# A change to a kernel

A Trainium2 kernel in raw Bass. Each change is traced through the code before it is run; then its result is given, and at the end why.

## The inputs

From the reference program:

~~~python
kernel_name = 'mk_adj_preln_d2_adj_r2_819f32'
~~~

The reference program's inputs, by name, type and shape:

~~~text
x: float32 [3327, 256]
adj: float32 [3327, 3327]
L0_gnn_W1: float32 [256, 64]
L0_gnn_W2: float32 [64, 64]
L0_gnn_W3: float32 [256, 64]
L0_gnn_U1: float32 [2, 256, 256]
L0_gnn_U2: float32 [2, 256, 256]
L0_gnn_U3: float32 [2, 256, 256]
L0_gnn_gamma: float32 [256]
L0_gnn_beta: float32 [256]
L1_gnn_weight: float32 [256, 256]
L1_gnn_bias: float32 [256]
L1_gnn_node_w: float32 [256, 1]
L1_gnn_edge_w: float32 [256, 256]
~~~

## The kernel

This version passes the check below. Parts that the changes do not touch are left out, as marked.

~~~python
from contextlib import ExitStack
import numpy as np
import concourse.bass as bass
from concourse import mybir
ALU = mybir.AluOpType
ACT = mybir.ActivationFunctionType
F32 = mybir.dt.float32
F16 = mybir.dt.float16
BF16 = mybir.dt.bfloat16
I8 = mybir.dt.int8
AX = mybir.AxisListType
P = 128
N = 3327
NT = -(-N // P)
NPAD = NT * P
D = 256
DA = 64
KC = D // P
HALF = NT // 2
CH = 512
NCH = -(-N // CH)
NPAIR = NT // 2
GRP = 4
NGRP = -(-NT // GRP)
EPS = 1e-5
P_NUC = 0.9
NEG_BIG = -9000000000000000.0
BISECT = 19
LOG_STEP = 8.0
LEAST = 0.9 * (1 - P_NUC) / N
HROW = D + 1 + NT
TRIPLES = -(-NT // 3)
BEATS = 2 * BISECT + 2
MARGIN = 2.0 ** -19
PIECES = (0, 7, 14, 20, 26)
NPIECE = len(PIECES) - 1
class Own:
    def __init__(self, eng, sem):
        self.eng, self.sem, self.base, self.n = eng, sem, 0, 0
    def start(self, base):
        self.base, self.n = base, 0
    def link(self, ins):
        self.n += 1
# ... lines 44 to 49 left out
def program(nc, x, adjT, adjR, W1T, W2, W3, U1, U2, U3, gamma, beta, weight, bias, node_w, edge_w, ident_in, out):
    with ExitStack() as ctx:
        def scratch(name, shape):
            return nc.dram_tensor(name, shape, F32, kind="Internal").ap()
# ... lines 54 to 59 left out
        psum = [ctx.enter_context(nc.psum_tensor(f"bank{b}", [P, CH], F32)) for b in range(8)]
        def sb_in(stack):
            return lambda name, shape, dt: stack.enter_context(nc.sbuf_tensor(name, shape, dt))
        def sem_in(stack):
            held = []
            def sem(name):
                held.append(stack.enter_context(nc.semaphore(name)))
                return held[-1]
# ... lines 68 to 70 left out
                    def _(pool):
                        for s in held:
                            pool.sem_clear(s)
# ... lines 74 to 103 left out
def phase_h(nc, sem_in, psum, sb_in, env):
# ... lines 105 to 107 left out
    BATCH = (0, 2, 6, 10, 14, 18, 22, 26)
    NB = len(BATCH) - 1
    psW, psX, psK = psum[0], psum[1:4], psum[4:8]
    with ExitStack() as c:
# ... lines 112 to 122 left out
        S = {n: sem("h_" + n) for n in (
# ... lines 124 to 177 left out
            def low_parts(t):
                cols = slice(t * P, (t + 1) * P)
                dve.wait_ge(S["k_high"], t + 1)
                dve.wait_ge(S["q_high"], t + 1)
                nc.vector.tensor_tensor(kl2[:, cols], psK[t % 4][:, 0:P], kh2[:, cols], ALU.subtract)
                nc.vector.tensor_tensor(qs[DA:P, cols], psK[t % 4][DA:P, P:2 * P], q16[DA:P, t % 4, :], ALU.subtract).then_inc(S["qk_low"], 1)
# ... lines 184 to 193 left out
        def _(act):
# ... lines 195 to 198 left out
            def columns(t):
                act.wait_ge(S["xt_done"], t + 1)
                if t >= 2:
                    act.wait_ge(S["qk_done"], t - 1)
                nc.scalar.activation(xT[:, t % 2], psX[t % 3][:, 0:D].rearrange("p (c n) -> p c n", c=KC), ACT.Copy).then_inc(S["xt_ready"], 1)
            def high_parts(t):
                act.wait_ge(S["qk_done"], t + 1)
                nc.scalar.activation(kh2[:, t * P:(t + 1) * P], psK[t % 4][:, 0:P], ACT.Copy).then_inc(S["k_high"], 1)
                if t >= 4:
                    act.wait_ge(S["qk_low"], t - 3)
                    act.wait_ge(S["q_kept"], t - 3)
                nc.scalar.activation(q16[:, t % 4, :], psK[t % 4][:, P:2 * P], ACT.Copy).then_inc(S["q_high"], 1)
            act.wait_ge(S["w12_done"], 1)
            for half in range(2):
                nc.scalar.activation(wq2[:, :, half * DA:(half + 1) * DA],
                                     psW[:, 0:KC * DA].rearrange("p (c n) -> p c n", c=KC), ACT.Copy).then_inc(S["w12_ready"], 1)
            for t in range(NT + 3):
                if t < NT:
# ... lines 217 to 222 left out
        def _(pe):
            def turn(t):
                pe.wait_ge(S["h_ready"], t + 1)
                if t >= 3:
                    pe.wait_ge(S["xt_ready"], t - 2)
                for k in range(KC):
                    last = nc.tensor.transpose(psX[t % 3][:, k * P:(k + 1) * P], hb[:, t, k * P:(k + 1) * P], ident[:])
                last.then_inc(S["xt_done"], 1)
            def project(t):
                pe.wait_ge(S["xt_ready"], t + 1)
                if t >= 4:
                    pe.wait_ge(S["qk_low"], t - 3)
                for n, w in enumerate((wk2, wq2)):
                    for k in range(KC):
                        last = nc.tensor.matmul(psK[t % 4][:, n * P:(n + 1) * P], w[:, k, :], xT[:, t % 2, k, :], start=(k == 0), stop=(k == KC - 1))
                last.then_inc(S["qk_done"], 1)
# ... lines 239 to 243 left out
            for t in range(NT + 2):
# ... lines 245 to 249 left out
                if t >= 2:
                    project(t - 2)
def due(b, start, stop, count):
    def before(x):
        return min(max(x - start, 0), stop - start) * count // (stop - start)
    return range(before(b), before(b + 1))
def roles(g):
    return [r for r in (0, 1, 2) if 3 * g + r < NT]
def load_order(g):
    return [r for r in (2, 0, 1) if r in roles(g)]
def home(g, r):
    return 3 * (g % 2) + (r + g // 2) % 3
def rate(it):
    if it + 1 < BISECT:
        up = 2.0 ** (LOG_STEP / 2 ** (it + 1))
        return up, 1.0 / up
    return 1.0 - MARGIN, 2.0 ** (-LOG_STEP / 2 ** it) * (1.0 - MARGIN)
def layer_step(nc, sem_in, psum, sb_in, s, qk, s_op, a_op, env):
    qs, kh2, kl2 = qk
    adjT, adjR, ident, csum, rinv, cinv = (env[n] for n in ("adjT", "adjR", "ident", "csum", "rinv", "cinv"))
    sxT_d, su_d, zu_d, sx_d, xa_d = (env[n] for n in ("sxT_d", "su_d", "zu_d", "sx_d", "xa_d"))
    U1, U2, U3 = env["U1"], env["U2"], env["U3"]
    SW = D * (s + 1)
    SN = SW + (1 - s)
    SX = NT if s == 0 else 0
    tag = f"s{s}_"
    NSLAB = 2 if s else 3
    RSX, RXA = (1, 2) if s else (4, 3)
    TURN, STRIDE = 21, 5
    psL, psT, psA, psS = psum[0:2], psum[2:4], psum[4:6], psum[6:8]
    LOADS = [(g, r) for g in range(TRIPLES) for r in load_order(g)]
    DONE = [(g, r) for g in range(TRIPLES) for r in roles(g)]
    USES = []
    for g in range(TRIPLES):
        USES += [("quad", NGRP * (3 * g + r) + q) for r in roles(g) for q in range(NGRP)]
        if s == 0:
            USES += [(kind, 3 * g + r) for r in roles(g) for kind in ("turn", "su", "zu", "qk")]
    PLACE = {use: v for v, use in enumerate(USES)}
    with ExitStack() as c:
        sb = sb_in(c)
        sem, cleared = sem_in(c)
        rows = sb(tag + "rows", [P, 6, NPAD], F32)
        dump = sb(tag + "dump", [P, N], BF16)
        adump = sb(tag + "adump", [P, N], I8 if s else BF16)
        slab = sb(tag + "slab", [P, NSLAB, 7, P], F32)
        wT = sb(tag + "wT", [P, 2, CH], F32)
# ... lines 296 to 298 left out
        nb, Z, target, mid, hit, mass, kept, rk = (
            sb(tag + n, [P, 6], F32) for n in ("nb", "Z", "target", "mid", "hit", "mass", "kept", "rk"))
        cnt, gap, base, over, sgn, fac = (sb(tag + n, [P, 1], F32) for n in ("cnt", "gap", "base", "over", "sgn", "fac"))
        mean_rate = sb(tag + "mean_rate", [P, BISECT], F32)
        u12 = sb(tag + "u12", [P, KC, 2 * D], F32)
        S = {n: sem(tag + n) for n in (
# ... lines 305 to 328 left out
        mass_done = [sem(f"{tag}mass{r}") for r in range(2)]
        begun, mid_ready, hit_ready = ([sem(f"{tag}{n}{r}") for r in range(2)] for n in ("begun", "mid", "hit"))
        def st(t, g, r):
            k = 3 * (g % 2) + r
            return t[:, k:k + 1]
        def row(g, r):
            return rows[:, home(g, r), 0:N]
        def w2d(ap):
            return ap.rearrange("(c p) n -> p c n", p=P)
        def bank_of(kind, i):
            return psT[PLACE[kind, i] % 2]
# ... lines 340 to 342 left out
        def _(sp):
            def strips(i):
# ... lines 345 to 353 left out
                elif p == 0:
                    if t >= 2:
                        sp.wait_ge(S["slab_used"], NPIECE * (t - 1))
                    sp.dma_start(xT[:, t % 2], sxT_d[t]).then_inc(xt_in[t % 2], 16)
            if s == 1:
# ... lines 359 to 373 left out
        def _(pool):
            for it in range(BISECT):
                up, down = rate(it)
                nc.gpsimd.memset(mean_rate[:, it:it + 1], (up + down) / 2 * (1.0 if it + 1 < BISECT else -1.0)).then_inc(S["rates"], 1)
            if s == 0:
                for t in range(NT):
                    pool.wait_ge(S["q_high"], t + 1)
                    nc.gpsimd.tensor_copy(qs1[0:DA, t * P:(t + 1) * P], q16[0:DA, :]).then_inc(S["q_kept"], 1)
        @block.scalar
        def _(act):
            def exponent(l):
                g, r = LOADS[l]
                act.wait_ge(S["nb_ready"], l + 1)
                nc.scalar.activation(row(g, r), row(g, r), ACT.Exp, bias=st(nb, g, r),
                                     accum_out=st(Z, g, r)).then_inc(S["exp_done"], 1)
            def begin(g):
                act.wait_ge(S["exp_done"], LOADS.index((g, 2)) + 1)
                nc.scalar.activation(st(target, g, 2), st(Z, g, 2), ACT.Copy, scale=2.0 * P_NUC).then_inc(S["a_begun"], 1)
                nc.scalar.activation(st(mid, g, 2), st(Z, g, 2), ACT.Copy, scale=-LEAST * 2.0 ** LOG_STEP).then_inc(S["a_begun"], 1)
                act.wait_ge(S["a_begun"], 2 * (g + 1))
            def sides(g, n):
                nc.scalar.activation(base[:], st(mid, g, 2), ACT.Identity, scale=float(N), bias=st(target, g, 2)).then_inc(S["a_base"], 1)
            def settle(g, it):
                n = BISECT * g + it
                up, down = rate(it)
                last = -1.0 if it + 1 == BISECT else 1.0
                act.wait_ge(S["a_base"], n + 1)
                act.wait_ge(S["a_eval"], 2 * n + 1)
                nc.scalar.activation(over[:], cnt[:], ACT.Identity, scale=st(mid, g, 2), bias=base[:]).then_inc(S["a_over"], 1)
                act.wait_ge(S["a_over"], n + 1)
                act.wait_ge(S["a_eval"], 2 * n + 2)
                nc.scalar.activation(sgn[:], gap[:], ACT.Sign, scale=-2.0, bias=over[:]).then_inc(S["a_sgn"], 1)
                act.wait_ge(S["a_sgn"], n + 1)
                nc.scalar.activation(fac[:], sgn[:], ACT.Identity, scale=last * (down - up) / 2, bias=mean_rate[:, it:it + 1]).then_inc(S["a_fac"], 1)
                act.wait_ge(S["a_fac"], n + 1)
                nc.scalar.activation(st(mid, g, 2), st(mid, g, 2), ACT.Copy, scale=fac[:]).then_inc(S["a_mid"], 1)
                act.wait_ge(S["a_mid"], n + 1)
            def evacuate(n):
                w = P * len(group_blocks(n % NGRP))
                act.wait_ge(S["tr_done"], n + 1)
                if n >= 2:
                    act.wait_ge(S["ax_done"], n - 1)
                nc.scalar.activation(wT[:, n % 2, 0:w], bank_of("quad", n)[:, 0:w], ACT.Copy).then_inc(S["ev_done"], 1)
            def attended(f):
                act.wait_ge(S["ax_done"], NGRP * (f + 1))
                act.wait_ge(S["rk_ready"], f + 1)
                if s == 0 and f >= RXA:
                    act.wait_ge(S["turned"], f - RXA + 1)
                if s == 1 and f >= RXA:
                    act.wait_ge(xa_stored[f % 2], 16 * (f // 2))
                nc.scalar.activation(xa_out[:, f % RXA], psA[f % 2][:, 0:D], ACT.Copy, scale=rk[:, f % 6:f % 6 + 1]).then_inc(S["acc_free"], 1)
                if s == 1:
                    act.wait_ge(S["acc_free"], f + 1)
                    act.dma_start(xa_d[f], xa_out[:, f % 2]).then_inc(xa_stored[f % 2], 16)
            def swept(t):
                act.wait_ge(S["slab_used"], NPIECE * (t + 1))
                if s == 0 and t >= RSX:
                    act.wait_ge(S["turned"], t - RSX + 1)
                if s == 1 and t >= 1:
                    act.wait_ge(S["sx_stored"], 16 * t)
                if s == 0:
                    nc.scalar.activation(parts[:, t, :], psS[t % 2][:, D:SN + NT], ACT.Copy).then_inc(S["col_done"], 1)
                nc.scalar.activation(sx_out[:, t % RSX], psS[t % 2][:, 0:SW], ACT.Copy).then_inc(S["sa_free"], 1)
                if s == 1:
                    act.wait_ge(S["sa_free"], t + 1)
                    act.dma_start(sx_d[t], sx_out[:, 0]).then_inc(S["sx_stored"], 16)
            def columns(t):
                act.wait_ge(S["turned"], t + 1)
                if t >= 1:
                    act.wait_ge(S["qk_done"], t)
                    act.wait_ge(S["xt_stored"], 16 * t)
                nc.scalar.activation(xT[:], bank_of("turn", t).rearrange("p (c n) -> p c n", n=P), ACT.Copy).then_inc(S["xt_ready"], 1)
            def send_columns(t):
                act.wait_ge(S["xt_ready"], t + 1)
                act.dma_start(sxT_d[t], flat(xT[:, 0:KC, :])).then_inc(S["xt_stored"], 16)
            def mixed(t):
                act.wait_ge(S["su_done"], t + 1)
                act.wait_ge(S["rinv_ready"], t // 3 + 1)
                if t >= 1:
                    act.wait_ge(S["su_stored"], 16 * t)
                nc.scalar.activation(su_out[:, 0:D], bank_of("su", t)[:, 0:D], ACT.Copy, scale=rinv[:, t:t + 1]).then_inc(S["su_taken"], 1)
                nc.scalar.activation(su_out[:, D:2 * D], bank_of("su", t)[:, D:2 * D], ACT.Copy).then_inc(S["su_taken"], 1)
            def send_mixed(t):
                act.wait_ge(S["su_taken"], 2 * (t + 1))
                act.dma_start(su_d[t], su_out[:]).then_inc(S["su_stored"], 16)
            def mixed_attended(t):
                act.wait_ge(S["zu_done"], t + 1)
                if t >= 1:
                    act.wait_ge(S["zu_stored"], 16 * t)
                nc.scalar.activation(zu_out[:], bank_of("zu", t)[:], ACT.Copy).then_inc(S["zu_taken"], 1)
            def send_attended(t):
                act.wait_ge(S["zu_taken"], t + 1)
                act.dma_start(zu_d[t], zu_out[:]).then_inc(S["zu_stored"], 16)
            def high_parts(t):
                act.wait_ge(S["qk_done"], t + 1)
                nc.scalar.activation(kh1[:, t * P:(t + 1) * P], bank_of("qk", t)[:, 0:P], ACT.Copy).then_inc(S["k_high"], 1)
                if t >= 1:
                    act.wait_ge(S["qk_low"], t)
                    act.wait_ge(S["q_kept"], t)
                nc.scalar.activation(q16[:], bank_of("qk", t)[:, P:2 * P], ACT.Copy).then_inc(S["q_high"], 1)
            def fill(g, b):
                if g >= 1:
                    quads = NGRP * len(roles(g - 1))
                    for n in due(b, 1, 1 + quads, quads):
                        evacuate(3 * NGRP * (g - 1) + n)
                    for n in due(b, 3, 3 + quads, quads):
                        if n % NGRP == NGRP - 1:
                            attended(3 * (g - 1) + n // NGRP)
                    if b == 2:
                        swept(3 * (g - 1) + len(roles(g - 1)) - 1)
                for k in due(b, 12, 32, 2):
                    if g < TRIPLES and k < len(roles(g)) - 1:
                        swept(3 * g + k)
                if s == 0 and g >= 1:
                    for r in roles(g - 1):
                        t, after = 3 * (g - 1) + r, b - TURN - STRIDE * r
                        if after == 1:
                            columns(t)
                        if after == 2:
                            send_columns(t)
                        if after == 3:
                            mixed(t)
                        if after == 4:
                            send_mixed(t)
                            mixed_attended(t)
                        if after == 5:
                            send_attended(t)
                            high_parts(t)
                if g + 1 < TRIPLES:
                    when = (20, 29, 37)[-len(roles(g + 1)):]
                    if b in when:
                        exponent(3 * (g + 1) + when.index(b))
            act.wait_ge(S["rows_zero"], 1)
            for l in range(3):
                exponent(l)
            act.wait_ge(S["rates"], BISECT)
            for g in range(TRIPLES):
                if 2 in roles(g):
                    begin(g)
                for it in range(BISECT):
                    n = BISECT * g + it
                    if 2 in roles(g):
                        nc.scalar.activation(adump[:], row(g, 2), ACT.Sign, bias=st(mid, g, 2), accum_out=cnt[:]).then_inc(S["a_eval"], 1)
                        sides(g, n)
                    fill(g, 2 * it)
                    if 2 in roles(g):
                        act.wait_ge(S["a_eval"], 2 * n + 1)
                        nc.scalar.activation(adump[:], row(g, 2), ACT.Relu, bias=st(mid, g, 2), accum_out=gap[:]).then_inc(S["a_eval"], 1)
                    fill(g, 2 * it + 1)
                    if 2 in roles(g):
                        settle(g, it)
            for b in range(BEATS):
                fill(TRIPLES, b)
            if s == 0:
                for n in ("xt_stored", "su_stored", "zu_stored"):
                    act.wait_ge(S[n], 16 * NT)
            else:
                act.wait_ge(S["sx_stored"], 16 * NT)
                for i in range(2):
                    act.wait_ge(xa_stored[i], 16 * (NT // 2))
        @block.vector
        def _(dve):
            def take(n):
                l, ch = divmod(n, NCH)
                g, r = LOADS[l]
                w = chunk_width(ch)
                if ch == 0 and g >= 2:
                    old = next(q for q in roles(g - 2) if home(g - 2, q) == home(g, r))
                    dve.wait_ge(S["tr_done"], NGRP * (3 * (g - 2) + old + 1))
                dve.wait_ge(S["lg_done"], n + 1)
                nc.vector.tensor_scalar(rows[:, home(g, r), ch * CH:ch * CH + w], psL[n % 2][:, 0:w], 1.0, None, ALU.mult, ALU.max,
                                        accum_out=mx[:, home(g, r), ch:ch + 1]).then_inc(S["lg_free"], 1)
            def highest(l):
                g, r = LOADS[l]
                dve.wait_ge(S["lg_free"], NCH * (l + 1))
                nc.vector.tensor_reduce(st(nb, g, r), mx[:, home(g, r)], AX.X, ALU.max, negate=True).then_inc(S["nb_ready"], 1)
            def begin(g, r):
                dve.wait_ge(S["exp_done"], LOADS.index((g, r)) + 1)
                nc.vector.tensor_scalar(st(target, g, r), st(Z, g, r), P_NUC, None, ALU.mult).then_inc(begun[r], 1)
                nc.vector.tensor_scalar(st(mid, g, r), st(Z, g, r), LEAST * 2.0 ** LOG_STEP, None, ALU.mult).then_inc(begun[r], 1)
            def evaluate(g, it, r):
                n = BISECT * g + it
                if it == 0:
                    dve.wait_ge(begun[r], 2 * (g + 1))
                else:
                    dve.wait_ge(mid_ready[r], n)
                if n + r >= 1:
                    dve.wait_ge(mass_done[1 - r], n + r)
                nc.vector.scalar_tensor_tensor(out=dump[:], in0=row(g, r), scalar=st(mid, g, r), in1=row(g, r),
                                               op0=ALU.is_gt, op1=ALU.mult, accum_out=st(mass, g, r)).then_inc(mass_done[r], 1)
            def judge(g, it, r):
                n = BISECT * g + it
                up, down = rate(it)
                dve.wait_ge(mass_done[r], n + 1)
                nc.vector.tensor_scalar(st(hit, g, r), st(mass, g, r), st(target, g, r), up - down, ALU.is_ge, ALU.mult).then_inc(hit_ready[r], 1)
            def move(g, it, r):
                n = BISECT * g + it
                dve.wait_ge(hit_ready[r], n + 1)
                nc.vector.tensor_scalar(st(mid, g, r), st(hit, g, r), rate(it)[1], st(mid, g, r), ALU.add, ALU.mult).then_inc(mid_ready[r], 1)
            def cut(g, r):
                f = 3 * g + r
                if r == 2:
                    dve.wait_ge(S["a_mid"], BISECT * (g + 1))
                else:
                    dve.wait_ge(mid_ready[r], BISECT * (g + 1))
                nc.vector.scalar_tensor_tensor(out=row(g, r), in0=row(g, r), scalar=st(mid, g, r), in1=row(g, r),
                                               op0=ALU.is_gt, op1=ALU.mult,
                                               accum_out=kept[:, f % 6:f % 6 + 1]).then_inc(S["w_ready"], 1)
            def scale(f):
                dve.wait_ge(S["w_ready"], f + 1)
                if f >= 6:
                    dve.wait_ge(S["acc_free"], f - 5)
                nc.vector.reciprocal(rk[:, f % 6:f % 6 + 1], kept[:, f % 6:f % 6 + 1]).then_inc(S["rk_ready"], 1)
            def row_sums(g):
                n = len(roles(g))
                dve.wait_ge(S["col_done"], 3 * g + n)
                nc.vector.tensor_scalar(parts[:, 3 * g:3 * g + n, 0], parts[:, 3 * g:3 * g + n, 0], 1e-12, None, ALU.max).then_inc(S["rsum_ready"], 1)
            def row_rates(g):
                n = len(roles(g))
                dve.wait_ge(S["rsum_ready"], g + 1)
                nc.vector.reciprocal(rinv[:, 3 * g:3 * g + n], parts[:, 3 * g:3 * g + n, 0]).then_inc(S["rinv_ready"], 1)
            def low_parts(t):
                cols = slice(t * P, (t + 1) * P)
                dve.wait_ge(S["k_high"], t + 1)
                dve.wait_ge(S["q_high"], t + 1)
                nc.vector.tensor_tensor(kl1[:, cols], bank_of("qk", t)[:, 0:P], kh1[:, cols], ALU.subtract)
                nc.vector.tensor_tensor(qs1[DA:P, cols], bank_of("qk", t)[DA:P, P:2 * P], q16[DA:P, :], ALU.subtract).then_inc(S["qk_low"], 1)
            def column_rates():
                nc.vector.tensor_scalar(csum[:], csum[:], 1.0, None, ALU.add).then_inc(S["c_own"], 1)
                dve.wait_ge(S["c_own"], 1)
                nc.vector.tensor_scalar(csum[:], csum[:], 1e-12, None, ALU.max).then_inc(S["c_own"], 1)
                dve.wait_ge(S["c_own"], 2)
                nc.vector.reciprocal(cinv[:], csum[:]).then_inc(S["cinv_ready"], 1)
            def scale_operand(p):
                n = PIECES[p + 1] - PIECES[p]
                dve.wait_ge(S["cinv_ready"], 1)
                dve.wait_ge(x2_in[p], 16)
                back = s_op[:, PIECES[p]:PIECES[p + 1], D:2 * D]
                nc.vector.tensor_tensor(back, back, cinv[:, PIECES[p]:PIECES[p + 1]].unsqueeze(2).to_broadcast([P, n, D]),
                                        ALU.mult).then_inc(S["x2_ready"], 1)
            nc.vector.memset(rows[:, :, N:NPAD], 0.0).then_inc(S["rows_zero"], 1)
            if s == 1:
                column_rates()
            for n in range(3 * NCH):
                take(n)
                if n % NCH == NCH - 1:
                    highest(n // NCH)
            for g in range(TRIPLES):
                for r in range(2):
                    begin(g, r)
                for it in range(BISECT):
                    for r in range(2):
                        b = 2 * it + r
                        evaluate(g, it, r)
                        if it + r >= 1:
                            move(g, it + r - 1, 1 - r)
                        judge(g, it, r)
                        if g >= 1 and b == 2:
                            cut(g - 1, 2)
                        if g >= 1 and b == 3:
                            for q in roles(g - 1):
                                scale(3 * (g - 1) + q)
                        if s == 0 and g >= 1:
                            if b == 10:
                                row_sums(g - 1)
                            if b == 11:
                                row_rates(g - 1)
                            for q in roles(g - 1):
                                if b == TURN + STRIDE * q + 6:
                                    low_parts(3 * (g - 1) + q)
                        if s == 1 and g == 0:
                            for p in range(NPIECE):
                                if b == 2 + 3 * p:
                                    scale_operand(p)
                        if g + 1 < TRIPLES:
                            loads = len(roles(g + 1))
                            start = 35 - 9 * loads
                            for n in due(b - 1, start, 35, NCH * loads):
                                if n % NCH == NCH - 1:
                                    highest(3 * (g + 1) + n // NCH)
                            for n in due(b, start, 35, NCH * loads):
                                take(3 * NCH * (g + 1) + n)
                cut(g, 0)
                move(g, BISECT - 1, 1)
                cut(g, 1)
            for q in roles(TRIPLES - 1):
                scale(3 * (TRIPLES - 1) + q)
            if s == 0:
                row_sums(TRIPLES - 1)
                row_rates(TRIPLES - 1)
                nc.vector.tensor_reduce(csum[:], parts[:, :, 1:1 + NT].rearrange("p t j -> p j t"), AX.X, ALU.add).then_inc(S["csum_done"], 1)
                for q in roles(TRIPLES - 1):
                    low_parts(3 * (TRIPLES - 1) + q)
        @block.tensor
        def _(pe):
            def logits(n):
                l, ch = divmod(n, NCH)
                g, r = LOADS[l]
                t = 3 * g + r
                w = chunk_width(ch)
                if n >= 2:
                    pe.wait_ge(S["lg_free"], n - 1)
                cols = slice(ch * CH, ch * CH + w)
                lhs = qs[:, t * P:(t + 1) * P]
                nc.tensor.matmul(psL[n % 2][:, 0:w], lhs, kh2[:, cols], start=True, stop=False)
                nc.tensor.matmul(psL[n % 2][:, 0:w], lhs, kl2[:, cols], start=False, stop=True).then_inc(S["lg_done"], 1)
            def sweep(i, half):
                t, p = divmod(i, NPIECE)
                middle = (PIECES[p] + PIECES[p + 1]) // 2
# ... lines 683 to 706 left out
                if half:
                    ins.then_inc(S["slab_used"], 1)
            def claim(kind, i):
                v = PLACE[kind, i]
                if v >= 2:
# ... lines 712 to 723 left out
            def transposes(n):
# ... lines 725 to 731 left out
                ins.then_inc(S["tr_done"], 1)
            def attend(n):
                f, q = divmod(n, NGRP)
                if q == 0 and f >= 2:
                    pe.wait_ge(S["acc_free"], f - 1)
                if s == 1 and n == 0:
                    pe.wait_ge(S["xab_in"], 16)
                pe.wait_ge(S["ev_done"], n + 1)
                for k, j in enumerate(group_blocks(q)):
                    ins = nc.tensor.matmul(psA[f % 2][:, 0:D], wT[:, n % 2, k * P:(k + 1) * P], a_op[:, j, 0:D],
                                           start=(j == 0), stop=(j == NT - 1))
                ins.then_inc(S["ax_done"], 1)
            def turn(t):
                pe.wait_ge(S["sa_free"], t + 1)
                pe.wait_ge(S["acc_free"], t + 1)
                bank = claim("turn", t)
                for k in range(KC):
                    nc.tensor.transpose(bank[:, k * P:(k + 1) * P], sx_out[:, t % RSX, k * P:(k + 1) * P], ident[:])
                for k in range(KC):
                    ins = nc.tensor.transpose(bank[:, (KC + k) * P:(KC + k + 1) * P], xa_out[:, t % RXA, k * P:(k + 1) * P], ident[:])
                ins.then_inc(S["turned"], 1)
            def mix_swept(t):
                if t == 0:
                    pe.wait_ge(S["weights"], 64)
                pe.wait_ge(S["xt_ready"], t + 1)
                bank = claim("su", t)
                for k in range(KC):
                    ins = nc.tensor.matmul(bank[:], xT[:, k, :], u12[:, k, :], start=(k == 0), stop=(k == KC - 1))
                ins.then_inc(S["su_done"], 1)
            def mix_attended(t):
                bank = claim("zu", t)
                nc.tensor.matmul(bank[:], xT[:, KC, :], u3[:, 0, :], start=True, stop=False)
                nc.tensor.matmul(bank[:, 0:D], ident[:], s_op[:, t, 0:D], start=False, stop=False, skip_group_check=True)
                nc.tensor.matmul(bank[:], xT[:, KC + 1, :], u3[:, 1, :], start=False, stop=True).then_inc(S["zu_done"], 1)
            def project(t):
                bank = claim("qk", t)
                for n, w in enumerate((wk2, wq2)):
                    for k in range(KC):
                        ins = nc.tensor.matmul(bank[:, n * P:(n + 1) * P], w[:, k, :], xT[:, KC + k, :], start=(k == 0), stop=(k == KC - 1))
                ins.then_inc(S["qk_done"], 1)
            pe.wait_ge(S["rows_zero"], 1)
            for n in range(3 * NCH):
                logits(n)
            for g in range(TRIPLES + 1):
                for b in range(BEATS):
                    if g + 1 < TRIPLES:
                        loads = len(roles(g + 1))
                        for n in due(b, 34 - 9 * loads, 34, NCH * loads):
                            logits(3 * NCH * (g + 1) + n)
                    if g >= 1:
                        first = 3 * NGRP * (g - 1)
                        quads = NGRP * len(roles(g - 1))
                        for n in due(b, 0, quads, quads):
                            transposes(first + n)
                        for n in due(b, 1, 1 + quads, quads):
                            attend(first + n)
                        if s == 0:
                            for r in roles(g - 1):
                                t, after = 3 * (g - 1) + r, b - TURN - STRIDE * r
                                if after == 0:
                                    turn(t)
                                if after == 2:
                                    mix_swept(t)
                                if after == 3:
                                    mix_attended(t)
                                if after == 4:
                                    project(t)
                    if g < TRIPLES:
                        first = 12 if s == 1 and g == 0 else 3
                        for i in due(b, first, BEATS - 1, 2 * NPIECE * len(roles(g))):
                            sweep(3 * NPIECE * g + i // 2, i % 2)
def flat(ap):
    return ap.rearrange("p a d -> p (a d)")
def phase_mid(nc, sem_in, psum, sb_in, env):
    ident, zu_d, x1_d = env["ident"], env["zu_d"], env["x1_d"]
    sx_d, xa_d, rinv, cinv = (env[n] for n in ("sx_d", "xa_d", "rinv", "cinv"))
    hth, htl, sup, natt_in = (env[n] for n in ("hth", "htl", "sup", "natt_in"))
    LAG = 3
    RING = 8
    CELLS = 3
    psH, psR = psum[0:4], psum[4:8]
    with ExitStack() as c:
# ... lines 814 to 831 left out
        S = {n: sem("m_" + n) for n in (
# ... lines 833 to 924 left out
            def low_parts(t):
                cols = slice(t * P, (t + 1) * P)
                dve.wait_ge(S["hi_ready"], 2 * (t + 1))
                nc.vector.tensor_tensor(htl[:, :, cols], psR[t % 4][:, 0:D].rearrange("p (c n) -> p c n", c=KC), hth[:, :, cols], ALU.subtract)
                nc.vector.tensor_tensor(sup[:, t, D:2 * D], psR[t % 4][:, D:2 * D], sup[:, t, 0:D], ALU.subtract)
                nc.vector.tensor_copy(natt_in[:, t:t + 1], psH[t % 4][:, D:D + 1]).then_inc(S["pr_taken"], 1)
# ... lines 931 to 959 left out
            def columns(t):
                act.wait_ge(S["ht_done"], t + 1)
                if t >= 4:
                    act.wait_ge(S["pr_done"], t - 3)
                nc.scalar.activation(hT[:, t % 4], psH[t % 4][:, 0:D].rearrange("p (c n) -> p c n", c=KC), ACT.Copy).then_inc(S["ht_ready"], 1)
            def high_parts(t):
                cols = slice(t * P, (t + 1) * P)
                act.wait_ge(S["pr_done"], t + 1)
                nc.scalar.activation(hth[:, :, cols], psR[t % 4][:, 0:D].rearrange("p (c n) -> p c n", c=KC), ACT.Copy).then_inc(S["hi_ready"], 1)
                nc.scalar.activation(sup[:, t, 0:D], psR[t % 4][:, D:2 * D], ACT.Copy).then_inc(S["hi_ready"], 1)
# ... lines 970 to 978 left out
            def turn(t):
                pe.wait_ge(S["h2_ready"], t + 1)
                if t >= 4:
                    pe.wait_ge(S["pr_taken"], t - 3)
                for k in range(KC):
                    last = nc.tensor.transpose(psH[t % 4][:, k * P:(k + 1) * P], h2[:, t % 4, k * P:(k + 1) * P], ident[:])
                last.then_inc(S["ht_done"], 1)
            def project(t):
                if t == 0:
                    pe.wait_ge(S["weights"], 48)
                if t >= 4:
                    pe.wait_ge(S["pr_taken"], t - 3)
                pe.wait_ge(S["ht_ready"], t + 1)
                for d in range(KC):
                    for k in range(KC):
                        nc.tensor.matmul(psR[t % 4][:, d * P:(d + 1) * P], ew[:, k, d * P:(d + 1) * P], hT[:, t % 4, k, :], start=(k == 0), stop=(k == KC - 1))
                for k in range(KC):
                    nc.tensor.matmul(psR[t % 4][:, D:2 * D], hT[:, t % 4, k, :], wt[:, k, :], start=(k == 0), stop=(k == KC - 1))
                for k in range(KC):
                    last = nc.tensor.matmul(psH[t % 4][:, D:D + 1], hT[:, t % 4, k, :], nw[:, k, :], start=(k == 0), stop=(k == KC - 1))
                last.then_inc(S["pr_done"], 1)
# ... lines 1000 to 1004 left out
def phase_edges(nc, sem_in, psum, sb_in, env):
# ... lines 1006 to 1008 left out
    AHEAD = 2
    with ExitStack() as c:
# ... lines 1011 to 1018 left out
        bias = sb("e_bias", [P, D], F32)
# ... lines 1020 to 1025 left out
        S = {n: sem("e_" + n) for n in (
# ... lines 1027 to 1060 left out
            def exponent(t):
                act.wait_ge(S["nb_ready"], t + 1)
                nc.scalar.activation(em[:, t % 3, 0:N], em[:, t % 3, 0:N], ACT.Exp, bias=nb[:, t % 3:t % 3 + 1],
                                     accum_out=den[:, t % 3:t % 3 + 1]).then_inc(S["exp_done"], 1)
# ... lines 1065 to 1095 left out
            def take(t, ch):
                n = NCH * t + ch
                w = chunk_width(ch)
                if ch == 0 and t >= 3:
                    dve.wait_ge(S["tr_done"], NGRP * (t - 2))
                dve.wait_ge(S["lg_done"], n + 1)
                if ch == 0:
                    dve.wait_ge(S["pen_ready"], t + 1)
                cols = slice(ch * CH, ch * CH + w)
                nc.vector.tensor_tensor(em[:, t % 3, cols], psL[n % 2][:, 0:w], pen[:, t % 2, cols], ALU.add).then_inc(S["lg_free"], 1)
            def highest(t):
                dve.wait_ge(S["lg_free"], NCH * (t + 1))
                nc.vector.tensor_reduce(nb[:, t % 3:t % 3 + 1], em[:, t % 3, 0:N], AX.X, ALU.max, negate=True).then_inc(S["nb_ready"], 1)
# ... lines 1109 to 1175 left out
            def attend(t, q):
                n = NGRP * t + q
                if q == 0 and t >= 2:
                    pe.wait_ge(S["out_ready"], t - 1)
                pe.wait_ge(S["lo_done"], n + 1)
                acc = psA[t % 2][:, 0:D]
                for k, j in enumerate(group_blocks(q)):
                    blk = slice(k * P, (k + 1) * P)
                    nc.tensor.matmul(acc, wh[:, n % 4, blk], sup[:, j, 0:D], start=(j == 0), stop=False)
                    nc.tensor.matmul(acc, wh[:, n % 4, blk], sup[:, j, D:2 * D], start=False, stop=False)
                    ins = nc.tensor.matmul(acc, wl[:, n % 4, blk], sup[:, j, 0:D], start=False, stop=(j == NT - 1))
                ins.then_inc(S["ax_done"], 1)
# ... lines 1188 to 1199 left out
_OUT = (P, NT, D)
def kernel(**inputs):
# ... lines 1202 to 1223 left out
    args = {k: nc.dram_tensor(k + "_dram", v.shape, mybir.dt.from_np(v.dtype), kind="ExternalInput").ap() for k, v in arrays.items()}
    out = nc.dram_tensor("out_dram", _OUT, F32, kind="ExternalOutput").ap()
# ... lines 1226 to 1230 left out
~~~

## The check

Each version is built for the chip and then run in the instruction-level simulator with its race detector on. The run must end, and the outputs must be finite and agree with the reference within bounds. A version can fail by a data race, a semaphore race, a deadlock, NaN or inf, wrong values, a read of memory that it has not written, or a refusal by the build. The simulator fills memory that was never written with NaN and refuses most reads of bytes that still belong to an earlier tile. The race detector takes semaphore waits and drains, with what follows from them, as order. Queue order serves between TensorE's matmuls and transposes, except in the row-tile case below; on another engine it does not order a compute instruction's write after an earlier compute instruction's read, whatever the distance. It also counts as data races, when nothing orders them, two engines on one PSUM bank and 32-partition quadrant, reads included; two matmuls from different row tiles of one tiling mode into one bank and quadrant; and two Pool instructions in which different Q7 cores both read or both write the same 16 partitions, the cores being counted from each operand's start partition. A wait on an engine's compute instruction covers its earlier compute instructions. Most reads of SBUF or PSUM bytes last written under another tensor's name are refused, padding included.

## Change 1, to the kernel above

~~~diff
--- before.py
+++ after.py
@@ -31,6 +31,9 @@
 HROW = D + 1 + NT
 TRIPLES = -(-NT // 3)
 BEATS = 2 * BISECT + 2
+LAST = TRIPLES - 1
+FIRST_PART = 10
+APART = 14
 MARGIN = 2.0 ** -19
 PIECES = (0, 7, 14, 20, 26)
 NPIECE = len(PIECES) - 1
@@ -256,9 +259,9 @@
 def roles(g):
     return [r for r in (0, 1, 2) if 3 * g + r < NT]
 def load_order(g):
-    return [r for r in (2, 0, 1) if r in roles(g)]
+    return [r for r in ((1, 0) if g == LAST else (2, 0, 1)) if r in roles(g)]
 def home(g, r):
-    return 3 * (g % 2) + (r + g // 2) % 3
+    return 3 * (g % 2) + (2 - r if g == LAST else (r + g // 2) % 3)
 def rate(it):
     if it + 1 < BISECT:
         up = 2.0 ** (LOG_STEP / 2 ** (it + 1))
@@ -280,10 +283,13 @@
     LOADS = [(g, r) for g in range(TRIPLES) for r in load_order(g)]
     DONE = [(g, r) for g in range(TRIPLES) for r in roles(g)]
     USES = []
-    for g in range(TRIPLES):
+    ITEMS = ("turn", "su", "zu", "qk") if s == 0 else ()
+    for g in range(LAST):
         USES += [("quad", NGRP * (3 * g + r) + q) for r in roles(g) for q in range(NGRP)]
-        if s == 0:
-            USES += [(kind, 3 * g + r) for r in roles(g) for kind in ("turn", "su", "zu", "qk")]
+        USES += [(kind, 3 * g + r) for r in roles(g) for kind in ITEMS]
+    for r in roles(LAST):
+        USES += [("quad", NGRP * (3 * LAST + r) + q) for q in range(NGRP)]
+        USES += [(kind, 3 * LAST + r) for kind in ITEMS]
     PLACE = {use: v for v, use in enumerate(USES)}
     with ExitStack() as c:
         sb = sb_in(c)
@@ -386,10 +392,10 @@
                 act.wait_ge(S["nb_ready"], l + 1)
                 nc.scalar.activation(row(g, r), row(g, r), ACT.Exp, bias=st(nb, g, r),
                                      accum_out=st(Z, g, r)).then_inc(S["exp_done"], 1)
-            def begin(g):
-                act.wait_ge(S["exp_done"], LOADS.index((g, 2)) + 1)
-                nc.scalar.activation(st(target, g, 2), st(Z, g, 2), ACT.Copy, scale=2.0 * P_NUC).then_inc(S["a_begun"], 1)
-                nc.scalar.activation(st(mid, g, 2), st(Z, g, 2), ACT.Copy, scale=-LEAST * 2.0 ** LOG_STEP).then_inc(S["a_begun"], 1)
+            def begin(g, r):
+                act.wait_ge(S["exp_done"], LOADS.index((g, r)) + 1)
+                nc.scalar.activation(st(target, g, 2), st(Z, g, r), ACT.Copy, scale=2.0 * P_NUC).then_inc(S["a_begun"], 1)
+                nc.scalar.activation(st(mid, g, 2), st(Z, g, r), ACT.Copy, scale=-LEAST * 2.0 ** LOG_STEP).then_inc(S["a_begun"], 1)
                 act.wait_ge(S["a_begun"], 2 * (g + 1))
             def sides(g, n):
                 nc.scalar.activation(base[:], st(mid, g, 2), ACT.Identity, scale=float(N), bias=st(target, g, 2)).then_inc(S["a_base"], 1)
@@ -471,6 +477,19 @@
                     act.wait_ge(S["qk_low"], t)
                     act.wait_ge(S["q_kept"], t)
                 nc.scalar.activation(q16[:], bank_of("qk", t)[:, P:2 * P], ACT.Copy).then_inc(S["q_high"], 1)
+            def item(t, after):
+                if after == 1:
+                    columns(t)
+                if after == 2:
+                    send_columns(t)
+                if after == 3:
+                    mixed(t)
+                if after == 4:
+                    send_mixed(t)
+                    mixed_attended(t)
+                if after == 5:
+                    send_attended(t)
+                    high_parts(t)
             def fill(g, b):
                 if g >= 1:
                     quads = NGRP * len(roles(g - 1))
@@ -482,48 +501,46 @@
                     if b == 2:
                         swept(3 * (g - 1) + len(roles(g - 1)) - 1)
                 for k in due(b, 12, 32, 2):
-                    if g < TRIPLES and k < len(roles(g)) - 1:
+                    if k < len(roles(g)) - 1:
                         swept(3 * g + k)
                 if s == 0 and g >= 1:
                     for r in roles(g - 1):
-                        t, after = 3 * (g - 1) + r, b - TURN - STRIDE * r
-                        if after == 1:
-                            columns(t)
-                        if after == 2:
-                            send_columns(t)
-                        if after == 3:
-                            mixed(t)
-                        if after == 4:
-                            send_mixed(t)
-                            mixed_attended(t)
-                        if after == 5:
-                            send_attended(t)
-                            high_parts(t)
+                        item(3 * (g - 1) + r, b - TURN - STRIDE * r)
                 if g + 1 < TRIPLES:
                     when = (20, 29, 37)[-len(roles(g + 1)):]
                     if b in when:
                         exponent(3 * (g + 1) + when.index(b))
+            def fill_end(r, b):
+                t = 3 * LAST + r
+                if b == 0 and r == 0:
+                    swept(3 * LAST + len(roles(LAST)) - 1)
+                for q in due(b, 1, 1 + NGRP, NGRP):
+                    evacuate(NGRP * t + q)
+                if b == 9:
+                    attended(t)
+                if s == 0:
+                    item(t, b - 9)
             act.wait_ge(S["rows_zero"], 1)
             for l in range(3):
                 exponent(l)
             act.wait_ge(S["rates"], BISECT)
             for g in range(TRIPLES):
-                if 2 in roles(g):
-                    begin(g)
-                for it in range(BISECT):
+                r, rounds = (1, FIRST_PART) if g == LAST else (2, BISECT)
+                begin(g, r)
+                for it in range(rounds):
                     n = BISECT * g + it
-                    if 2 in roles(g):
-                        nc.scalar.activation(adump[:], row(g, 2), ACT.Sign, bias=st(mid, g, 2), accum_out=cnt[:]).then_inc(S["a_eval"], 1)
-                        sides(g, n)
+                    nc.scalar.activation(adump[:], row(g, r), ACT.Sign, bias=st(mid, g, 2), accum_out=cnt[:]).then_inc(S["a_eval"], 1)
+                    sides(g, n)
                     fill(g, 2 * it)
-                    if 2 in roles(g):
-                        act.wait_ge(S["a_eval"], 2 * n + 1)
-                        nc.scalar.activation(adump[:], row(g, 2), ACT.Relu, bias=st(mid, g, 2), accum_out=gap[:]).then_inc(S["a_eval"], 1)
+                    act.wait_ge(S["a_eval"], 2 * n + 1)
+                    nc.scalar.activation(adump[:], row(g, r), ACT.Relu, bias=st(mid, g, 2), accum_out=gap[:]).then_inc(S["a_eval"], 1)
                     fill(g, 2 * it + 1)
-                    if 2 in roles(g):
-                        settle(g, it)
-            for b in range(BEATS):
-                fill(TRIPLES, b)
+                    settle(g, it)
+            for b in range(2 * FIRST_PART, 2 * BISECT):
+                fill(LAST, b)
+            for r in roles(LAST):
+                for b in range(APART + 1):
+                    fill_end(r, b)
             if s == 0:
                 for n in ("xt_stored", "su_stored", "zu_stored"):
                     act.wait_ge(S[n], 16 * NT)
@@ -570,10 +587,41 @@
                 n = BISECT * g + it
                 dve.wait_ge(hit_ready[r], n + 1)
                 nc.vector.tensor_scalar(st(mid, g, r), st(hit, g, r), rate(it)[1], st(mid, g, r), ALU.add, ALU.mult).then_inc(mid_ready[r], 1)
+            def alone(it):
+                n = BISECT * LAST + it
+                if it == 0:
+                    dve.wait_ge(begun[0], 2 * (LAST + 1))
+                    dve.wait_ge(mass_done[1], n)
+                else:
+                    dve.wait_ge(mid_ready[0], n)
+                nc.vector.scalar_tensor_tensor(out=dump[:], in0=row(LAST, 0), scalar=st(mid, LAST, 0), in1=row(LAST, 0),
+                                               op0=ALU.is_gt, op1=ALU.mult, accum_out=st(mass, LAST, 0)).then_inc(mass_done[0], 1)
+                judge(LAST, it, 0)
+                move(LAST, it, 0)
+            def take_over():
+                dve.wait_ge(S["a_mid"], BISECT * LAST + FIRST_PART)
+                nc.vector.tensor_scalar(st(target, LAST, 1), st(Z, LAST, 1), P_NUC, None, ALU.mult).then_inc(begun[1], 1)
+                nc.vector.tensor_scalar(st(mid, LAST, 1), st(mid, LAST, 2), -1.0, None, ALU.mult).then_inc(mid_ready[1], 1)
+            def go_on(it):
+                n = BISECT * LAST + it - FIRST_PART
+                up, down = rate(it)
+                if it == FIRST_PART:
+                    dve.wait_ge(begun[1], 2 * LAST + 1)
+                    dve.wait_ge(mass_done[0], BISECT * TRIPLES)
+                dve.wait_ge(mid_ready[1], n + 1)
+                nc.vector.scalar_tensor_tensor(out=dump[:], in0=row(LAST, 1), scalar=st(mid, LAST, 1), in1=row(LAST, 1),
+                                               op0=ALU.is_gt, op1=ALU.mult, accum_out=st(mass, LAST, 1)).then_inc(mass_done[1], 1)
+                dve.wait_ge(mass_done[1], n + 1)
+                nc.vector.tensor_scalar(st(hit, LAST, 1), st(mass, LAST, 1), st(target, LAST, 1), up - down,
+                                        ALU.is_ge, ALU.mult).then_inc(hit_ready[1], 1)
+                dve.wait_ge(hit_ready[1], n + 1)
+                nc.vector.tensor_scalar(st(mid, LAST, 1), st(hit, LAST, 1), down, st(mid, LAST, 1), ALU.add, ALU.mult).then_inc(mid_ready[1], 1)
             def cut(g, r):
                 f = 3 * g + r
                 if r == 2:
                     dve.wait_ge(S["a_mid"], BISECT * (g + 1))
+                elif (g, r) == (LAST, 1):
+                    dve.wait_ge(mid_ready[1], BISECT * TRIPLES - FIRST_PART + 1)
                 else:
                     dve.wait_ge(mid_ready[r], BISECT * (g + 1))
                 nc.vector.scalar_tensor_tensor(out=row(g, r), in0=row(g, r), scalar=st(mid, g, r), in1=row(g, r),
@@ -618,52 +666,68 @@
                 take(n)
                 if n % NCH == NCH - 1:
                     highest(n // NCH)
-            for g in range(TRIPLES):
+            def between(g, b):
+                if g >= 1 and b == 2:
+                    cut(g - 1, 2)
+                if g >= 1 and b == 3:
+                    for q in roles(g - 1):
+                        scale(3 * (g - 1) + q)
+                if s == 0 and g >= 1:
+                    if b == 10:
+                        row_sums(g - 1)
+                    if b == 11:
+                        row_rates(g - 1)
+                    for q in roles(g - 1):
+                        if b == TURN + STRIDE * q + 6:
+                            low_parts(3 * (g - 1) + q)
+                if s == 1 and g == 0:
+                    for p in range(NPIECE):
+                        if b == 2 + 3 * p:
+                            scale_operand(p)
+                if g + 1 < TRIPLES:
+                    loads = len(roles(g + 1))
+                    start = 35 - 9 * loads
+                    for n in due(b - 1, start, 35, NCH * loads):
+                        if n % NCH == NCH - 1:
+                            highest(3 * (g + 1) + n // NCH)
+                    for n in due(b, start, 35, NCH * loads):
+                        take(3 * NCH * (g + 1) + n)
+            for g in range(LAST):
                 for r in range(2):
                     begin(g, r)
                 for it in range(BISECT):
                     for r in range(2):
-                        b = 2 * it + r
                         evaluate(g, it, r)
                         if it + r >= 1:
                             move(g, it + r - 1, 1 - r)
                         judge(g, it, r)
-                        if g >= 1 and b == 2:
-                            cut(g - 1, 2)
-                        if g >= 1 and b == 3:
-                            for q in roles(g - 1):
-                                scale(3 * (g - 1) + q)
-                        if s == 0 and g >= 1:
-                            if b == 10:
-                                row_sums(g - 1)
-                            if b == 11:
-                                row_rates(g - 1)
-                            for q in roles(g - 1):
-                                if b == TURN + STRIDE * q + 6:
-                                    low_parts(3 * (g - 1) + q)
-                        if s == 1 and g == 0:
-                            for p in range(NPIECE):
-                                if b == 2 + 3 * p:
-                                    scale_operand(p)
-                        if g + 1 < TRIPLES:
-                            loads = len(roles(g + 1))
-                            start = 35 - 9 * loads
-                            for n in due(b - 1, start, 35, NCH * loads):
-                                if n % NCH == NCH - 1:
-                                    highest(3 * (g + 1) + n // NCH)
-                            for n in due(b, start, 35, NCH * loads):
-                                take(3 * NCH * (g + 1) + n)
+                        between(g, 2 * it + r)
                 cut(g, 0)
                 move(g, BISECT - 1, 1)
                 cut(g, 1)
-            for q in roles(TRIPLES - 1):
-                scale(3 * (TRIPLES - 1) + q)
+            begin(LAST, 0)
+            rounds = 2 * BISECT - FIRST_PART
+            for b in range(2 * BISECT):
+                for e in due(b, 0, 2 * BISECT, rounds):
+                    if e < BISECT:
+                        alone(e)
+                    if e == BISECT - 1:
+                        cut(LAST, 0)
+                        scale(3 * LAST)
+                        take_over()
+                    if e >= BISECT:
+                        go_on(FIRST_PART + e - BISECT)
+                    if s == 0 and e == rounds - 3:
+                        row_sums(LAST)
+                    if s == 0 and e == rounds - 2:
+                        row_rates(LAST)
+                between(LAST, b)
+            cut(LAST, 1)
+            scale(3 * LAST + 1)
             if s == 0:
-                row_sums(TRIPLES - 1)
-                row_rates(TRIPLES - 1)
                 nc.vector.tensor_reduce(csum[:], parts[:, :, 1:1 + NT].rearrange("p t j -> p j t"), AX.X, ALU.add).then_inc(S["csum_done"], 1)
-                for q in roles(TRIPLES - 1):
-                    low_parts(3 * (TRIPLES - 1) + q)
+                for q in roles(LAST):
+                    low_parts(3 * LAST + q)
         @block.tensor
         def _(pe):
             def logits(n):
@@ -772,7 +836,16 @@
             pe.wait_ge(S["rows_zero"], 1)
             for n in range(3 * NCH):
                 logits(n)
-            for g in range(TRIPLES + 1):
+            def item(t, after):
+                if after == 0:
+                    turn(t)
+                if after == 2:
+                    mix_swept(t)
+                if after == 3:
+                    mix_attended(t)
+                if after == 4:
+                    project(t)
+            for g in range(TRIPLES):
                 for b in range(BEATS):
                     if g + 1 < TRIPLES:
                         loads = len(roles(g + 1))
@@ -787,19 +860,19 @@
                             attend(first + n)
                         if s == 0:
                             for r in roles(g - 1):
-                                t, after = 3 * (g - 1) + r, b - TURN - STRIDE * r
-                                if after == 0:
-                                    turn(t)
-                                if after == 2:
-                                    mix_swept(t)
-                                if after == 3:
-                                    mix_attended(t)
-                                if after == 4:
-                                    project(t)
-                    if g < TRIPLES:
-                        first = 12 if s == 1 and g == 0 else 3
-                        for i in due(b, first, BEATS - 1, 2 * NPIECE * len(roles(g))):
-                            sweep(3 * NPIECE * g + i // 2, i % 2)
+                                item(3 * (g - 1) + r, b - TURN - STRIDE * r)
+                    first = 12 if s == 1 and g == 0 else 3
+                    for i in due(b, first, BEATS - 1, 2 * NPIECE * len(roles(g))):
+                        sweep(3 * NPIECE * g + i // 2, i % 2)
+            for r in roles(LAST):
+                t = 3 * LAST + r
+                for b in range(APART + 1):
+                    for q in due(b, 0, NGRP, NGRP):
+                        transposes(NGRP * t + q)
+                    for q in due(b, 1, 1 + NGRP, NGRP):
+                        attend(NGRP * t + q)
+                    if s == 0:
+                        item(t, b - 9)
 def flat(ap):
     return ap.rearrange("p a d -> p (a d)")
 def phase_mid(nc, sem_in, psum, sb_in, env):
~~~

### Trace

1. The diff, in order.
- New constants: LAST = 8, FIRST_PART = 10, APART = 14.
- `load_order(8)` becomes (1, 0), and `home(8, r)` becomes 2 - r.
- USES: the last triple lists quads and items per row block. This concerns psT.
- ACT: `begin(g, r)`; `item` is factored out; `fill_end` is new. In g = 8 ACT runs 10 rounds on row (8,1), with state in column 2.
- DVE: `alone`, `take_over` and `go_on` are new, and `cut` gets a new wait. `between` holds the old side work. The last triple has a loop of its own, with `row_sums` and `row_rates` moved into it.
- PE: `item` is factored out and there is a per-block tail.

2. Loads. N = 3327 gives NT = 26, TRIPLES = 9, NCH = 7, NGRP = 7 and roles(8) = [0, 1]. LOADS[24] = (8,1) and LOADS[25] = (8,0). home(8,1) = 1 and home(8,0) = 2, while home(6,q) = q. `take` therefore finds old = 1 and waits tr_done >= 7*20 = 140, then old = 2 and 147. PE issues those quads by beats 13 and 20 of g = 7. The takes start at beat 17 and near 26. The slots are free, and `logits`, `exponent`, `highest` and `row` all go through LOADS and home. The body of `transposes` is left out.

3. ACT rounds in g = 8. `begin(8,1)` waits exp_done >= 25, reads Z[1], and writes target[2] and mid[2]. Could `cut(6,2)` on DVE still be reading mid[2]? It sits at beat 2 of g = 7, and exponent(24) waited nb_ready >= 25, a later DVE increment, so it is covered. a_begun reaches 18, as waited. For it = 0, n = 152: a_eval 305 and 306, a_base 153, a_mid 153. For it = 9, n = 161: a_mid 162. The adump, cnt, gap and base rewrites each follow the waits in `settle` or, for the Relu's write to adump, the a_eval wait in the round loop.

4. `alone`. it = 0: begun[0] is 16 + 2 = 18, and mass_done[1] >= 152 was reached by g = 7, which closes the dump rewrite. it = 1: mid_ready[0] >= 153, from the move just made. it = 18: n = 170, and its move brings mid_ready[0] to 171, which `cut(8,0)` waits for. `judge` and `move` wait on mass_done[0] and hit_ready[0] at n + 1, so every read of mass, hit and mid is closed before its next write.

5. `take_over`. It waits a_mid >= 152 + 10 = 162, ACT's final value. ACT's mid is negated and the -1.0 restores the sign. ACT's `last` factor flips only at it = 18, which it never runs. Does the direction agree? over - 2*gap equals 2*(0.9Z - mass); a positive sign yields `down`, as a miss does on DVE. Target[1] is rewritten as 0.9Z, not 1.8Z. begun[1] is 16 + 1 = 17 and `go_on` waits 17. mid_ready[1] is 152 + 1 = 153 and the first `go_on` (n = 152) waits 153. Old readers of mid[1] and target[1] in g = 6 were passed through w_ready and hit_ready waits.

6. `go_on`. The dump rewrite waits mass_done[0] >= 171 = 19*9. it = 10: mass_done[1] 153, hit_ready[1] 153, mid_ready[1] 154. it = 14: n = 156, waits 157, leaves 158. it = 18: n = 160, waits 161, leaves 162. `cut(8,1)` waits 171 - 10 + 1 = 162. Rounds total 28: e = 0..18 for `alone`, e = 19..27 for it = 10..18. The cut writes row(8,1), which ACT read as well; ACT's evaluations precede a_mid 162.

7. Can DVE block on ACT in a circle? `take_over` falls at e = 18, where (b+1)*28 >= 722, so b = 25. ACT reaches a_mid 162 after fill(8,19), which needs DVE only up to the scales of beat 3 (rk_ready up to 23). No circle there.

8. The moved `row_sums(8)` is the tighter place: e = 25 gives b = 35, and it waits col_done >= 26. That comes from swept(25) in fill_end(0, 0), after ACT's fill(8,37). Does ACT need DVE beats 35 to 37 before it? high_parts(23) at beat 36 waits qk_low >= 23, from low_parts(22) at DVE beat 32. mixed(23) waits rinv_ready 8, from beat 11. Neither needs low_parts(23) at beat 37.
swept(25) also waits slab_used >= 104; PE issues that by beat 38 of g = 8, before the tail. Its last item, project(23), is at beat 35. The printed bank distance is 2: su 23 follows qk 22, whose qk_low 23 comes at DVE beat 32. So DVE proceeds; `row_rates` at e = 26 waits rsum_ready 9.

9. Tail order on psT. PE per block: quads at beats 0..6, attends 1..7, items at 9, 11, 12, 13. USES for the last triple has that same order. For block 25 the first quads lie two places after zu 24 and qk 24, a succession every earlier triple boundary already has. `claim` and `transposes` are partly left out, so their waits are not guessed at. If quad 176 needs qk_low 25, low_parts(24) gives it after the DVE loop, on k_high and q_high 25 from ACT beat 14 of block 24. ACT issues that before block 25's evacuations, and DVE needs nothing from block 25 first.

10. ACT tail. evacuate q at beat q + 1; for n = 168 it waits tr_done 169 and ax_done 167. attended(24) at beat 9 waits ax_done 175, rk_ready 25 and turned 22. PE's turn(24) waits acc_free 25 and sa_free 25; turn(25) waits sa_free 26, from fill_end(0,0). high_parts(24) waits qk_low 24, DVE beat 37. high_parts(25) waits 25, low_parts(24). With s = 1 there are no items; attended waits for xa_stored, and ACT's final sx_stored 416 and xa_stored 208 counts hold.

11. kept and rk. cut(8,0) writes kept[0], last read by scale(18) in g = 7. attended(18) waited rk_ready 19 on ACT, and DVE later waited exp_done 26, a later ACT instruction: ordered. scale(24) waits w_ready 25 (cut(7,2) was the 24th) and acc_free 19. scale(25) waits 26 and 20. Final csum reads parts after col_done 26. No operand moves to a new memory or engine rule; new DVE ops have SBUF inputs from partition 0.

12. Weighing. No count disagrees and no circle was found. The riskiest new access is DVE reading mid[2] and later overwriting row(8,1), both shared with ACT. It is closed by `dve.wait_ge(S["a_mid"], BISECT * LAST + FIRST_PART)`. The residual risk is in the unprinted parts of `claim` and `transposes`. The forecast is a pass.

Verdict before the run: it passes the check (chance of passing: 88 in 100).

### Result

The version passed the check. It also gave the right result on a Trainium2 chip.

## Why change 1 passed

A near version deadlocked:

~~~text
DeadlockException: Deadlock detected!
simulate(): machine quiescent with 48 timeline(s) still parked — deadlock:
  core 0 I-12296: parked on SemWait { wait: SyncWait { sync_type: semaphore, id: 126, ant_name: Some("s0_lg_free"), wait_mode: sem_ge_imm, wait_value: Some(169), wait_reg: None }, receive_overhead_ns: 29 }
  core 0 I-1422: parked on SemWait { wait: SyncWait { sync_type: semaphore, id: 135, ant_name: Some("s0_slab_used"), wait_mode: sem_ge_imm, wait_value: Some(90), wait_reg: None }, receive_overhead_ns: 0 }
[cut]
~~~

From that version to this one:

~~~diff
--- before.py
+++ after.py
@@ -262,5 +262,5 @@
     return [r for r in ((1, 0) if g == LAST else (2, 0, 1)) if r in roles(g)]
 def home(g, r):
-    return 3 * (g % 2) + (r + g // 2) % 3
+    return 3 * (g % 2) + (2 - r if g == LAST else (r + g // 2) % 3)
 def rate(it):
     if it + 1 < BISECT:
~~~

The easiest place to break was the first load of the last triple, which `load_order` now makes (8,1). `take(168)` waits for `tr_done` of whichever row of triple 6 held its slot. With `2 - r if g == LAST`, `home(8, 1)` is 1, so the wait is 140. PE issues that quad at beat 13 of g = 7, before `logits(168)` at beat 17.

The near version's `(r + g // 2) % 3` gives `home(8, 1)` = 2, so `take(168)` waits for 147, which comes from PE beat 20. At beat 19 PE reaches `logits(170)` first, and it waits `lg_free` >= 169. Only `take(168)` supplies 169, so PE and DVE wait on each other.

The message shows exactly `s0_lg_free` 169. PE's sweeps through beat 18 leave `slab_used` at 89, so the parked wait for 90 is likely a consequence; its code in `strips` is not printed. The second load (8,0) now takes slot 2 and waits for 147, but `logits(177)`, which needs `take(175)`, comes only at beat 28. The rule comes from the code: each queue blocks in program order. The message shows one half of the circle, the wait for `lg_free` 169; the wait for `tr_done` 147 is not in the printed part and follows from the code.

The trace in hindsight. The forecast was right. Step 2 decided it: the slots map to waits 140 and 147, reached at beats 13 and 20. It did not name the tight wait, `lg_free` 169 at PE beat 19, nor what the old `home` would have done. One phrase there is false: "The takes start at beat 17 and near 26". By `due(b, 17, 35, 14)` take(168) is at beat 18 and take(175) at 27; the conclusion stands. Step 12 ranked the `mid[2]` read as riskiest, while the near run shows the slot order was the sharper risk. Steps 2 and 9 rested partly on left-out lines of `transposes` and `claim`; the pass settles that doubt for psT, on the chip run as well.

To carry over. When a change reorders loads into reused slots, recompute for the first load which old occupant its wait names, and compare the producer's beat for that count with the beat at which the same queue first blocks on the load's buffers.
